# A change to a kernel

A Trainium2 kernel in raw Bass. Each change is traced through the code before it is run; then its result is given, and at the end why.

## The inputs

From the reference program:

~~~python
kernel_name = 'mk_prb_d1_jaxref_r4_4993da'
_drawn_inputs = setup_inputs
def setup_inputs(seed: int=0):
    np.random.seed(seed)
    _w = jnp.asarray
    def _L0_attn_setup():
        import jax, jax.numpy as jnp
        import numpy as np
        EMBED_DIM = 256
        NUM_HEADS = 16
        HEAD_DIM = EMBED_DIM // NUM_HEADS
        LN_EPS = 1e-05
        def _layernorm(x, g, b):
            mu = jnp.mean(x, axis=-1, keepdims=True)
            var = jnp.mean(jnp.square(x - mu), axis=-1, keepdims=True)
            return (x - mu) * jax.lax.rsqrt(var + LN_EPS) * g + b
        key = jax.random.key(seed)
        ks = jax.random.split(key, 5)
        N, L, C = (32, 577, EMBED_DIM)
        x = jax.random.normal(ks[0], (N, L, C), dtype=jnp.float32)
        ln1_g = jnp.ones((C,), dtype=jnp.float32)
        ln1_b = jnp.zeros((C,), dtype=jnp.float32)
        w_in = jax.random.normal(ks[1], (3 * C, C), dtype=jnp.float32) * C ** (-0.5)
        b_in = jax.random.normal(ks[2], (3 * C,), dtype=jnp.float32) * 0.02
        w_out = jax.random.normal(ks[3], (C, C), dtype=jnp.float32) * C ** (-0.5)
        b_out = jax.random.normal(ks[4], (C,), dtype=jnp.float32) * 0.02
        return {'x': x, 'ln1_g': ln1_g, 'ln1_b': ln1_b, 'w_in': w_in, 'b_in': b_in, 'w_out': w_out, 'b_out': b_out}
    _L0_attn_in = _L0_attn_setup()
    def _L0_ffn_setup():
        import jax, jax.numpy as jnp
        import numpy as np
        EMB = 256
        FF = 4 * EMB
        def _ternary(w):
            scale = jnp.maximum(jnp.mean(jnp.abs(w)), 1e-08)
            w_t = jnp.clip(jnp.round(w / scale), -1.0, 1.0)
            return w + jax.lax.stop_gradient(w_t - w)
        key = jax.random.key(seed)
        kx, k1, k2, kb1, kb2 = jax.random.split(key, 5)
        x = jax.random.normal(kx, (4, 512, EMB), dtype=jnp.float32)
        lim1 = 1.0 / np.sqrt(EMB)
        lim2 = 1.0 / np.sqrt(FF)
        W1 = jax.random.uniform(k1, (FF, EMB), jnp.float32, -lim1, lim1)
        b1 = jax.random.uniform(kb1, (FF,), jnp.float32, -lim1, lim1)
        W2 = jax.random.uniform(k2, (EMB, FF), jnp.float32, -lim2, lim2)
        b2 = jax.random.uniform(kb2, (EMB,), jnp.float32, -lim2, lim2)
        return {'x': x, 'W1': W1, 'b1': b1, 'W2': W2, 'b2': b2}
    _L0_ffn_in = _L0_ffn_setup()
    _d = {'L0_attn_x': _L0_attn_in['x'], 'L0_attn_ln1_g': _L0_attn_in['ln1_g'], 'L0_attn_ln1_b': _L0_attn_in['ln1_b'], 'L0_attn_w_in': _L0_attn_in['w_in'], 'L0_attn_b_in': _L0_attn_in['b_in'], 'L0_attn_w_out': _L0_attn_in['w_out'], 'L0_attn_b_out': _L0_attn_in['b_out'], 'L0_ffn_W1': _L0_ffn_in['W1'], 'L0_ffn_b1': _L0_ffn_in['b1'], 'L0_ffn_W2': _L0_ffn_in['W2'], 'L0_ffn_b2': _L0_ffn_in['b2']}
    _x0 = _d['L0_attn_x']
    _d['L0_attn_x'] = jax.random.normal(jax.random.fold_in(jax.random.key(seed), 1), (2, 2048, 256), dtype=_x0.dtype)
    del _x0
    return _d
def setup_inputs(seed=0):
    import zlib
    import numpy as np
    out = dict(_drawn_inputs(seed))
    spreads = {'L0_attn_ln1_g': (1.0, 0.6), 'L0_attn_ln1_b': (0.0, 0.8)}
    factors = {'L0_attn_w_in': 8.0,
     'L0_attn_b_in': 8.0,
     'L0_attn_w_out': 8.0,
     'L0_attn_b_out': 64.0,
     'L0_ffn_b1': 25.32,
     'L0_ffn_b2': 64.0}
    for name, (base, spread) in spreads.items():
        noise = np.random.default_rng([zlib.crc32(name.encode()), seed]).standard_normal(out[name].shape)
        drawn = base * np.exp(spread * noise) if base else spread * noise
        out[name] = jnp.asarray(drawn.astype(out[name].dtype))
    for name, factor in factors.items():
        out[name] = (out[name] * factor).astype(out[name].dtype)
    return out
~~~

## The kernel

This version passes the check below. Parts that the changes do not touch are left out, as marked.

~~~python
from contextlib import ExitStack
import concourse.bass as bass
from concourse import mybir
F32 = mybir.dt.float32
F16 = mybir.dt.float16
I32 = mybir.dt.int32
ALU = mybir.AluOpType
ACT = mybir.ActivationFunctionType
AX = mybir.AxisListType
ds = bass.ds
P = 128
EPS = 1e-5
BANK = 512
ROT = 3
ROWS = 48
KROWS = 50
TILE = 64
TOP = 2.0 ** 12
SHIFT = 2.0 ** 15
EXPONENT = 0x7F800000
XS = 256.0
HTOP = 2.0 ** 14
AHEAD = 2
STEPS = 4
WARM = 16
PERIOD = "BBAPBBAPBBAPBBAP"
def wait(eng, sem, value):
    if not isinstance(value, int) or value > 0:
        eng.wait_ge(sem, value)
def attention_ffn(nc, x, cols, rows, w_qv, w_o, w_1, w_2, ident, out):
    NB, L, C = x.shape
    FF = w_1.shape[1] // (C // P)
    D = 16
    H = C // D
    NH = NB * H
    KC = C // P
    KF = FF // P
    NBLK = L // P
    NCH = L // BANK
    TG = BANK // P
    NT = NB * L // P
    NG = NT // TG
    HC = P // D
    NPER = NBLK // 2
    NA = NBLK * (NCH // 2)
    NE = NBLK * NCH
    W = 2 * BANK
    HALF = BANK // 2
    SCALE = 1.0 / float(D) ** 0.5
    assert NCH == 4 and NB == 2 and NH > 2 * ROT
    x_v = x.rearrange("b (g p t) c -> (b g) p t c", t=TG, p=P)
    out_v = out.rearrange("b (g p t) c -> (b g) p t c", t=TG, p=P)
    q_dram = nc.dram_tensor("q_parts", (2, C, NB * L), F16, kind="Internal").ap()
    o_dram = nc.dram_tensor("o_heads", (NH, NCH, 2 * D, BANK), F32, kind="Internal").ap()
    f_dram = nc.dram_tensor("norm_factors", (NG, BANK), F32, kind="Internal").ap()
    r_dram = nc.dram_tensor("o_recip", (NH, NCH, BANK), F32, kind="Internal").ap()
    ctx = ExitStack()
    with ctx:
        def sb(name, shape, dt=F32):
            return ctx.enter_context(nc.sbuf_tensor(name, shape, dt))
        def sem(name):
            return ctx.enter_context(nc.semaphore(name))
# ... lines 63 to 68 left out
        w1 = sb("w1", [P, KC * FF])
        w2 = sb("w2", [P, KF * C])
        w1t = sb("w1_ternary", [P, KC, FF], F16)
        w2t = sb("w2_ternary", [P, KF, C], F16)
        idf = sb("ident_f32", [P, P])
        idh = sb("ident_f16", [P, P], F16)
        ones = sb("ones", [P, P])
        col = sb("columns", [P, 3 * KC + KF])
        g_col, b_col, bq_col = (col[:, n * KC:(n + 1) * KC] for n in range(3))
        b1_col = col[:, 3 * KC:3 * KC + KF]
        row = sb("rows", [P, 4, C])
        bq_row, bv_row, bo_row, b2_row = (row[:, n, :] for n in range(4))
        bias_row = sb("bias_row", [P, C])
        wabs = sb("wabs", [P, 2])
        b1abs = sb("b1_abs", [P, KF + 1])
        thr = sb("thr", [P, 2])
        half = sb("half", [P, 2])
# ... lines 86 to 135 left out
        qp = sb("q_split", [P, KC, 2, BANK], F16)
        hid = sb("hidden", [P, KF, BANK])
        below = below_sb[:, :, :].rearrange("p i n -> p (i n)")
        scratch = [scr[:, n, :].rearrange("p (k c) -> p k c", k=KC) for n in range(4)]
        absq, absv, wqs, wvs = scratch
        wos, abso = absq, absv
        hp = [w[:, :].bitcast(F16).rearrange("p (f n) -> p f n", f=KF) for w in (w1, w2)]
        resid = sb("resid", [P, NT, C])
        v_all = sb("v_all", [P, NT, C])
# ... lines 145 to 155 left out
        def flat(t):
            return t[:, :, :].rearrange("p a b -> p (a b)")
        def f32(t, n):
            return flat(t).bitcast(F32)[:, n * BANK:(n + 1) * BANK]
# ... lines 160 to 165 left out
        NTILE = NT0 + NCH
        HR = P - D
        o_tile = [below_sb[:, n, :] for n in range(4)]
        r_tile = [scr[:, n, :] for n in range(4)]
        o_rest = [flat(t)[0:HR, n * BANK:(n + 1) * BANK] for t in (xn, qt) for n in range(2)]
        r_rest = [f32(t, n)[0:HR, :] for t in (w1t, w2t) for n in range(2)]
        on = [hid[:, n, :].bitcast(F16).rearrange("p (s n) -> p s n", s=2) for n in range(NT0)] + [x1, x2] + on_k
        on_rest = [scr[0:HR, n, :].bitcast(F16).rearrange("p (s n) -> p s n", s=2) for n in range(NCH)]
        o_last = [qp[:, k, :, :].rearrange("p s n -> p (s n)").bitcast(F32) for k in range(2)]
        def o_parts(g, k):
            if g < NCH:
                return on[KC * g + k]
            return on_rest[g - NCH] if k else on[NT0 + g - NCH]
        ps = ctx.enter_context(nc.psum_tensor("ps", [P, 8 * BANK], F32))
        def bank(b, n=1):
            return ps[:, b * BANK:(b + n) * BANK]
        tr_x = [bank(0), bank(1)]
        pq = [bank(4), bank(5)]
        pf = [bank(6), bank(7)]
        bound_q, bound_v, b_wv = pq[0][:, 0:C], pq[0][:, C:2 * C], pq[1][:, 0:C]
        total = [pf[0][:, 0:1], tr_x[0][:, 0:1]]
        bound_o = tr_x[1][:, 0:C]
        b_wq, sum_b1 = pq[1][:, C:C + KC], pq[1][:, C + KC:C + KC + 1]
# ... lines 189 to 192 left out
        py = [bank(2), bank(3)]
# ... lines 194 to 231 left out
        s_h = sem("hidden_psum")
        s_g = sem("gelu_done")
        s_h1 = sem("hidden_part1")
        s_h2 = sem("hidden_part2")
        s_f = sem("ffn_psum")
        s_ra = sem("resid_ffn_added")
        s_ld = [sem(f"head_loaded{i}") for i in range(ROT)]
# ... lines 239 to 272 left out
        BETWEEN = (1, 3, 5)
        EARLY = 6
        def tile(c):
            return TILE * (c % 2)
        def a_step(eng, h, v, a):
            pair = pa[a % 2]
            wait(eng, s_r, NA * h + a - 1)
            blk = a // 2
            for j in range(2):
                c = 2 * (a % 2) + j
                r = tile(c)
                mm = eng.matmul(pair[:, j * BANK:(j + 1) * BANK], key[v][r:r + ROWS, blk * P:(blk + 1) * P],
                                qry[v][r:r + ROWS, c * BANK:(c + 1) * BANK], start=True, stop=True)
            mm.then_inc(s_a, 1)
        MAX_AT = 56
        EVAC_AT = 3
        TURNS = NE + 1
        assert ROT * TURNS % len(pb) == 0
        def ring_bank(k, i, last):
            return pb[(TURNS * k + i + (i >= MAX_AT and not last)) % len(pb)]
        def max_bank(k):
            return pb[(TURNS * ((k + ROT - 1) % ROT) + MAX_AT) % len(pb)][:, 0:P // 2].bitcast(F16)
        def max_transpose(eng, h, k):
            eng.wait_ge(s_mp, 2 * h + 2)
            wait(eng, s_e, NE * (h - 1) + MAX_AT - len(pb) + 1)
            eng.transpose(max_bank(k)[0:2 * NBLK, 0:P], max_split[:, :, :].rearrange("p s k -> p (s k)"), idh[:, :]).then_inc(s_mt, 1)
        def pv_half(eng, h, kb, x):
            whole = kb in (0, NBLK - 1)
            if whole and x == 0:
                return
            if x == 0 or whole:
# ... lines 304 to 306 left out
                if kb == 0:
                    wait(eng, s_o, h)
            c0, c1 = (0, BANK) if whole else (x * HALF, (x + 1) * HALF)
            for c in range(NCH):
                mm = eng.matmul(pv[32 * c:32 * c + 2 * D, c0:c1], vst[:, kb, :],
                                prob[kb % 2][:, c * BANK + c0:c * BANK + c1], start=(kb == 0), stop=(kb == NBLK - 1))
            if x:
                mm.then_inc(s_pv, 1)
        def b_chunk(eng, h, v, kb, c):
            i = NCH * kb + c
# ... lines 317 to 320 left out
            elif MAX_AT <= i < MAX_AT + len(pb) - 1:
                eng.wait_ge(s_e, NE * h + i - len(pb) + 2)
            else:
                wait(eng, s_e, NE * h + i - len(pb) + 1)
            r = tile(c)
            eng.matmul(ring_bank(v, i, False), key[v][r:r + KROWS, kb * P:(kb + 1) * P],
                       qry[v][r:r + KROWS, c * BANK:(c + 1) * BANK], start=True, stop=True).then_inc(s_b, 1)
        def pe_head(eng, j, k):
            h = j * ROT + k
            first = h == 0
            left = NH - 1 - h
            i, kb, x = 0, -1, 0
            for q in range(NPER):
                steps = iter([(1 if q + AHEAD < NPER else 2, STEPS * ((q + AHEAD) % NPER) + n) for n in range(STEPS)])
                for what in PERIOD:
                    if what == "B":
# ... lines 337 to 340 left out
                    elif what == "P":
                        if kb >= 0:
                            pv_half(eng, h, kb, x)
                        elif not first:
                            pv_half(eng, h - 1, NBLK - 1, x)
                        kb, x = kb + x, 1 - x
                    else:
                        ahead, a = next(steps)
                        if left >= ahead:
# ... lines 350 to 352 left out
        def last_at(n):
            return [m for m in range(NBLK) if min(m // TG * TG + TG + 1 + m % TG, NBLK) == n]
        def last_chunk(eng, i):
            h, v = NH - 1, (NH - 1) % ROT
            kb, c = i % NBLK, i // NBLK
            if i == 0:
                eng.wait_ge(s_mr, 32 * (h + 1))
            eng.wait_ge(s_e, NE * h + i - len(pb) + 1)
            r = tile(i)
            eng.matmul(ring_bank(v, i, True), key[v][r:r + KROWS, kb * P:(kb + 1) * P],
                       qry[v][r:r + KROWS, c * BANK:(c + 1) * BANK], start=True, stop=True).then_inc(s_b, 1)
        def pv_block(eng, n):
            h, c, k0 = NH - 1, n // TG, n % TG * NCH
            eng.wait_ge(s_e, NE * h + NCH * (n + 1))
            if n == 0 or n == 2:
                eng.wait_ge(s_vs, 2 * h + 1 + n // 2)
            if k0 == 0:
                eng.wait_ge(s_o, h + max(0, c - 1))
            for j in range(NCH):
                mm = eng.matmul(pv_last[c % 2][32 * j:32 * j + 2 * D, :], vst[:, k0 + j, :],
                                prob[n % 2][:, j * BANK:(j + 1) * BANK], start=(k0 == 0), stop=(k0 == NBLK - NCH))
            mm.then_inc(s_pv, 1)
        def project(eng, n, j):
            g, t = n // 2, 2 * (n % 2) + j
            if j == 0:
                if n == 0:
                    eng.wait_ge(s_op, 1)
                if g < NCH:
                    eng.wait_ge(s_on, 3 * KC * (g + 1))
                else:
                    eng.wait_ge(s_on, 3 * (NT0 + g - NCH + 1))
                    eng.wait_ge(s_kn, g - NCH + 1)
                wait(eng, s_yd, n - 1)
            terms = [(k, a, b) for k in range(KC) for a, b in ((0, 0), (1, 0), (0, 1))]
            for m, (k, a, b) in enumerate(terms):
                rows = HR if g >= NCH and k else P
                mm = eng.matmul(py[n % 2][:, j * C:(j + 1) * C], o_parts(g, k)[0:rows, a, t * P:(t + 1) * P],
                                wop[0:rows, b, k, :], start=(m == 0), stop=(m == len(terms) - 1))
            if j:
                mm.then_inc(s_y, 1)
        def project_last(eng, m):
            c, t = m // TG, m % TG
            eng.wait_ge(s_o, NH + c)
            if m < 3 * TG:
                wait(eng, s_ld2, m)
            eng.matmul(pl[m][:, 0:C + 1], o_last[c % 2][:, t * P:(t + 1) * P], wl[:, :], start=True, stop=True).then_inc(s_yl, 1)
        def pe_last(eng):
            eng.wait_ge(s_r, NA * NH)
            eng.wait_ge(s_wl, 16 * 2 * NCH)
            for n in range(NBLK):
                for j in range(2):
                    last_chunk(eng, NCH * n + j)
                if n:
                    pv_block(eng, n - 1)
                else:
                    pv_half(eng, NH - 2, NBLK - 1, 1)
                for j in range(2, NCH):
# ... lines 410 to 417 left out
        NPC = 4
        block = ctx.enter_context(nc.Block())
        @block.sync
        def _(sp):
            def load_x(g):
                sp.dma_start(resid[:, g * TG:(g + 1) * TG, :], x_v[g]).then_inc(s_x[g], 16)
# ... lines 424 to 428 left out
            def store_factors(g):
                sp.wait_ge(s_fc, 2 * (g + 1))
                sp.dma_start(f_dram[g].rearrange("(t p) -> p t", p=P), f_col[:, g % 2, :], allow_slow_non_contiguous=True).then_inc(s_fs, 16)
            def load_factors(g):
                sp.wait_ge(s_fs, 16 * (g + 1))
                wait(sp, s_qf, KC * g)
                sp.dma_start(f_row[:, :], f_dram[g:g + 1, :].to_broadcast((P, BANK))).then_inc(s_fl, 16)
# ... lines 436 to 451 left out
            def store_q(g):
                if g + 1 < NG:
                    load_factors(g + 1)
                sp.wait_ge(s_q2, KC * (g + 1))
                for k in range(KC):
                    sp.dma_start(q_dram[:, k * P:(k + 1) * P, g * BANK:(g + 1) * BANK].rearrange("s p n -> p s n"),
                                 qp[:, k, :, :]).then_inc(s_qs, 16)
                if g + 2 < NG:
                    store_factors(g + 2)
            def load_head(h, v):
                b, hh = h // H, h % H
                src = q_dram[:, ds(hh * D, D), ds(b * L, L)]
                for r in (0, TILE):
                    sp.dma_start(key[v][r:r + 2 * D, :], src).then_inc(s_ld[v], 16)
                    sp.dma_start(key[v][r + 2 * D:r + 3 * D, :], src[0]).then_inc(s_ld[v], 16)
                    sp.dma_start(qry[v][r:r + 2 * D, :], src[0:1].to_broadcast((2, D, L))).then_inc(s_ld[v], 16)
                    sp.dma_start(qry[v][r + 2 * D:r + 3 * D, :], src[1]).then_inc(s_ld[v], 16)
            def max_rows_in(h, v):
                sp.wait_ge(s_mc, h + 1)
                for r in (0, TILE):
                    sp.dma_start(qry[v][r + ROWS:r + KROWS, :].rearrange("s (k p) -> s k p", p=P), max_rows[:, :]).then_inc(s_mr, 16)
            def store_o(h):
                sp.wait_ge(s_o, h + 1)
                sp.dma_start(o_dram[h].rearrange("c r n -> (c r) n"), o_sb[:, :]).then_inc(s_os, 16)
# ... lines 476 to 486 left out
            def sums_in(n):
                h0, h1 = pieces[n]
                sp.wait_ge(s_os, 16 * h1)
                sp.dma_start(sums[n], o_dram[h0:h1, :, D, :].rearrange("h c n -> (h c) n")).then_inc(s_sl, 16)
            def recip_out(n):
                h0, h1 = pieces[n]
                sp.wait_ge(s_rc, n + 1)
                sp.dma_start(r_dram[h0:h1].rearrange("h c n -> (h c) n"), rsum[n]).then_inc(s_rw, 16)
            def load_pair(j):
                sp.wait_ge(s_rw, 16 if KC * j < NT0 else 32)
                wait(sp, s_on, 3 * 2 * (j - 1))
                for n in range(2 * j, 2 * j + 2):
                    h0, c = (n % KC * HC, n // KC) if n < NT0 else (H, n - NT0)
                    sp.dma_start(o_tile[n % 4], o_dram[h0:h0 + HC, c, 0:D, :]).then_inc(s_ol[j % 2], 16)
                    sp.dma_start(r_tile[n % 4],
                                 r_dram[h0:h0 + HC, c:c + 1, :].to_broadcast((HC, D, BANK))).then_inc(s_ol[j % 2], 16)
            def load_rest(j, t, src):
                sp.dma_start(t, src).then_inc(s_kl[j], 16)
            PIECE_AT = {H + 1: 0, H + HC + 1: 1}
            PAIR_AT = {H + 4 + j: j for j in range(NT0 // 2)}
# ... lines 507 to 528 left out
            for g in range(NG):
                rows = [(0, TG)] if g + 1 < NG else [(t, t + 1) for t in range(TG)]
                sp.wait_ge(s_yd, 2 * (g + 1))
                for t0, t1 in rows:
                    wait(sp, s_ld2, TG * (g - NCH) + t1 if g >= NCH else 0)
                    sp.dma_start(out_v[g][:, t0:t1, :], resid[:, g * TG + t0:g * TG + t1, :]).then_inc(s_out, 16)
            sp.wait_ge(s_out, 16 * (NG - 1 + TG))
        @block.gpsimd
        def _(pool):
            sets = [(expo[:, :, :], -0.5), (vst[:, :, :], 1.0), (unit[:, :], 1.0 / SHIFT),
                    (key[0][TILE // 2:TILE, :], SHIFT)]
            for n, (dst, value) in enumerate(sets):
                pool.memset(dst, value).then_inc(s_pc, 1)
                pool.wait_ge(s_pc, n + 1)
            pool.memset(wl[:, :], 0.0).then_inc(s_wz, 1)
            def rsqrt(g):
                pool.wait_ge(s_ln, 4 * g + 3)
                pool.tensor_tensor(rstd[:, :, :], veps[:, :, :], expo[:, :, :], ALU.pow).then_inc(s_rs, 1)
            rsqrt(0)
            pool.wait_ge(s_row, 16)
            pool.tensor_tensor(bias_row[:, :], bo_row, b2_row, ALU.add).then_inc(s_row, 1)
            for g in range(1, NG):
                rsqrt(g)
            def add_bias(g):
                pool.wait_ge(s_ra, 2 * (g + 1))
                for t in range(g * TG, (g + 1) * TG):
                    last = pool.tensor_tensor(resid[:, t, :], resid[:, t, :], bias_row[:, :], ALU.add)
                last.then_inc(s_xb, 1)
            def stage(h, n):
                b, hh = h // H, h % H
                k0 = n * NBLK // 2
                pool.tensor_copy(vst[:, k0:k0 + NBLK // 2, 0:D],
                                 v_all[:, ds(b * NBLK + k0, NBLK // 2), ds(hh * D, D)]).then_inc(s_vs, 1)
            def split_max(h):
                pool.wait_ge(s_m, h + 1)
                wait(pool, s_mt, h)
                pool.tensor_tensor(max_split[:, 0, :], neg_max[:, :], unit[:, :], ALU.mult)
                pool.tensor_tensor(max_rest[:, :], neg_max[:, :], unit[:, :], ALU.mult).then_inc(s_mp, 1)
                pool.wait_ge(s_mp, 2 * h + 1)
                pool.tensor_tensor(max_split[:, 1, :], max_rest[:, :], max_split[:, 0, :], ALU.subtract).then_inc(s_mp, 1)
            pool.wait_ge(s_vd, 2 * NG // NB)
            stage(0, 0)
            stage(0, 1)
            split_max(0)
            pool.wait_ge(s_row, 17)
            for g in range(NG):
                add_bias(g)
            pool.wait_ge(s_vd, 2 * NG)
            def normalise(j):
                pool.wait_ge(s_ol[j % 2], 64 * (j // 2 + 1))
                for n in range(2 * j, 2 * j + 2):
                    o = o_tile[n % 4]
                    pool.tensor_tensor(o, o, r_tile[n % 4], ALU.mult).then_inc(s_on, 1)
                    pool.wait_ge(s_on, 3 * n + 1)
                    pool.tensor_copy(on[n][:, 0, :], o).then_inc(s_on, 1)
                    pool.wait_ge(s_on, 3 * n + 2)
                    pool.tensor_tensor(on[n][:, 1, :], o, on[n][:, 0, :], ALU.subtract).then_inc(s_on, 1)
            PAIR_AT = {H + 5 + j: j for j in range(NT0 // 2)}
            PAIR_AT.update({H + HC + 5 + j: NT0 // 2 + j for j in range((NTILE - NT0) // 2)})
            for h in range(1, NH):
                pool.wait_ge(s_pv, NBLK * h - NBLK // 2)
                stage(h, 0)
                split_max(h)
                pool.wait_ge(s_pv, NBLK * h)
                stage(h, 1)
                if h in PAIR_AT:
                    normalise(PAIR_AT[h])
        @block.vector
        def _(dve):
            dve.memset(ones[:, :], 1.0).then_inc(s_c, 1)
            def ternary(j, src, dst):
# ... lines 600 to 603 left out
                dve.wait_ge(s_wd, n + 1)
                dve.tensor_scalar(half[:, j:j + 1], thr[:, j:j + 1], 0.5, None, ALU.mult)
                dve.tensor_scalar(nhalf[:, j:j + 1], thr[:, j:j + 1], -0.5, None, ALU.mult).then_inc(s_wd, 1)
                dve.wait_ge(s_wd, n + 2)
                dve.tensor_scalar(below, src[:, :], nhalf[:, j:j + 1], None, ALU.is_lt).then_inc(s_wd, 1)
                dve.wait_ge(s_wd, n + 3)
                dve.scalar_tensor_tensor(out=dst[:, :, :].rearrange("p k n -> p (k n)"), in0=src[:, :],
                                         scalar=half[:, j:j + 1], in1=below, op0=ALU.is_gt,
                                         op1=ALU.subtract).then_inc(s_wd, 1)
            def stats_of(g):
# ... lines 614 to 624 left out
                wait(dve, s_rs, g)
                dve.tensor_scalar(veps[:, 0, :], mv[:, :, 1], EPS, None, ALU.add)
                dve.tensor_scalar(veps[:, 1, :], mv[:, :, 1], 1.0 + EPS, EPS * EPS, ALU.mult, ALU.add).then_inc(s_ln, 1)
            def norm(g):
# ... lines 629 to 640 left out
            def second_parts(g):
                dve.wait_ge(s_tr, g + 1)
                for k in range(KC):
                    dve.wait_ge(s_x1, KC * g + k + 1)
                    dve.scalar_tensor_tensor(out=x2[:, k, :], in0=tr_x[k], scalar=XS, in1=x1[:, k, :],
                                             op0=ALU.mult, op1=ALU.subtract).then_inc(s_x2, 1)
            def q_split(g):
                dve.wait_ge(s_fl, 16 * (g + 1))
                for k in range(KC):
                    dve.wait_ge(s_q, KC * g + k + 1)
                    dve.tensor_tensor(qt[:, k, :], pq[k], f_row[:, :], ALU.mult).then_inc(s_qf, 1)
                wait(dve, s_qs, 16 * KC * g)
                for k in range(KC):
                    dve.wait_ge(s_qa, KC * g + k + 1)
                    dve.scalar_tensor_tensor(out=qp[:, k, 1, :], in0=qt[:, k, :], scalar=sbq_col[:, k:k + 1], in1=qp[:, k, 0, :],
                                             op0=ALU.add, op1=ALU.subtract).then_inc(s_q2, 1)
            def value(g, j):
                dve.wait_ge(s_v, 2 * g + j + 1)
                for t in range(2):
                    last = dve.scalar_tensor_tensor(out=v_all[:, g * TG + 2 * j + t, :], in0=pq[j][:, t * C:(t + 1) * C],
                                                    scalar=f_col[:, g % 2, 2 * j + t:2 * j + t + 1], in1=bvs[:, :],
                                                    op0=ALU.mult, op1=ALU.add)
                last.then_inc(s_vd, 1)
            def add_ffn(g, j):
                r = resid[:, g * TG + 2 * j:g * TG + 2 * j + 2, :]
                dve.wait_ge(s_f, 2 * g + j + 1)
                dve.scalar_tensor_tensor(out=r, in0=pf[j].rearrange("p (t c) -> p t c", c=C), scalar=hu[:, 0:1], in1=r,
                                         op0=ALU.mult, op1=ALU.add).then_inc(s_ra, 1)
            def reach_of_q():
                dve.wait_ge(s_abs, 1)
                dve.tensor_tensor(reach[:, :], gabs[:, :], babs[:, :], ALU.add).then_inc(s_sg, 1)
                dve.wait_ge(s_sg, 1)
                for k in range(KC):
                    dve.tensor_scalar(b_rep[:, k, :], ones[:, :], b_col[:, k:k + 1], None, ALU.mult)
                    last = dve.tensor_scalar(reach_rep[:, k, :], ones[:, :], reach[:, k:k + 1], None, ALU.mult)
                last.then_inc(s_sg, 1)
            def sigma():
# ... lines 678 to 682 left out
                dve.tensor_reduce(bound[:, 0:1], bound_row[:, :], AX.X, ALU.max)
                dve.tensor_scalar(bound[:, 1:2], sum_b1, float(C), None, ALU.add)
                dve.tensor_reduce(bound[:, 2:3], vbound_row[:, :], AX.X, ALU.max).then_inc(s_sg, 1)
                dve.wait_ge(s_sg, 4)
# ... lines 687 to 689 left out
                dve.wait_ge(s_sg, 5)
                dve.tensor_scalar(floor2[:, :].bitcast(I32), bound[:, :].bitcast(I32), EXPONENT, None,
                                  ALU.bitwise_and).then_inc(s_sg, 1)
                dve.wait_ge(s_sg, 6)
                dve.reciprocal(inv2[:, :], floor2[:, :])
                dve.tensor_scalar(hu[:, :], floor2[:, 1:2], 1.0 / HTOP, None, ALU.mult)
                dve.tensor_scalar(vun[:, :], floor2[:, 2:3], 1.0 / HTOP, None, ALU.mult)
                dve.tensor_scalar(unsig[:, :], floor2[:, 0:1], 1.0 / TOP, None, ALU.mult).then_inc(s_sg, 1)
                dve.wait_ge(s_sg, 7)
                dve.tensor_scalar(gq_col[:, :], g_col, inv2[:, 0:1], TOP, ALU.mult, ALU.mult)
                dve.tensor_scalar(gv_col[:, :], g_col, inv2[:, 2:3], HTOP, ALU.mult, ALU.mult)
                dve.tensor_scalar(sbq_col[:, :], bqe_col[:, :], inv2[:, 0:1], TOP, ALU.mult, ALU.mult)
                dve.tensor_scalar(hs[:, :], inv2[:, 1:2], HTOP, None, ALU.mult)
                dve.tensor_scalar(vsc[:, :], inv2[:, 2:3], HTOP, None, ALU.mult)
                dve.tensor_scalar(esc[:, :], unsig[:, :], unsig[:, 0:1], SCALE, ALU.mult, ALU.mult).then_inc(s_sg, 1)
                dve.wait_ge(s_sg, 8)
                dve.tensor_scalar(bvs[:, :], bv_sum[:, :], vsc[:, 0:1], None, ALU.mult).then_inc(s_sg, 1)
            def out_scale():
                dve.wait_ge(s_ob, 1)
                dve.tensor_reduce(obound[:, :], bound_o, AX.X, ALU.max).then_inc(s_od, 1)
                dve.wait_ge(s_od, 1)
                dve.tensor_scalar(obound[:, :], obound[:, :], 2.0 ** -40, 2.0 ** 60, ALU.max, ALU.min).then_inc(s_od, 1)
                dve.wait_ge(s_od, 2)
                dve.tensor_scalar(ofloor[:, :].bitcast(I32), obound[:, :].bitcast(I32), EXPONENT, None,
                                  ALU.bitwise_and).then_inc(s_od, 1)
                dve.wait_ge(s_od, 3)
                dve.reciprocal(oinv[:, :], ofloor[:, :])
                dve.tensor_scalar(yun[:, :], ofloor[:, :], vun[:, 0:1], 1.0 / HTOP, ALU.mult, ALU.mult).then_inc(s_od, 1)
                dve.wait_ge(s_od, 4)
                dve.tensor_scalar(osc[:, :], oinv[:, :], HTOP, None, ALU.mult).then_inc(s_od, 1)
            def results(g, rows=None):
                for i in range(KF // 2):
                    if rows and i:
                        rows(2 if g == NG - 1 else 1)
                    if i == KF // 2 - 1:
                        value(g, 0)
                    dve.wait_ge(s_h1, KF // 2 * g + i + 1)
                    if g == 0 and i == 0:
                        dve.wait_ge(s_wd, 8)
                    dve.scalar_tensor_tensor(out=hp[1][:, 2 * i:2 * i + 2, :], in0=hid[:, 2 * i:2 * i + 2, :],
                                             scalar=hs[:, 0:1], in1=hp[0][:, 2 * i:2 * i + 2, :],
                                             op0=ALU.mult, op1=ALU.subtract).then_inc(s_h2, 1)
            def max_step(h, a):
                if a == 0:
                    wait(dve, s_m, h)
                dve.wait_ge(s_a, NA * h + a + 1)
                dve.tensor_reduce(part_max[:, a // 2, a % 2:a % 2 + 1], pa[a % 2], AX.X, ALU.max).then_inc(s_r, 1)
            def split_max(h):
                dve.wait_ge(s_r, NA * (h + 1))
                wait(dve, s_mp, 2 * h)
                dve.tensor_reduce(neg_max[:, :], part_max[:, :, :], AX.X, ALU.max, negate=True).then_inc(s_m, 1)
            stats_of(0)
            reach_of_q()
            norm(0)
            sigma()
            second_parts(0)
            dve.wait_ge(s_wqs, KC + 1)
            dve.tensor_tensor(wqp[:, 1, :, :], wqs, wqp[:, 0, :, :], ALU.subtract).then_inc(s_wqp, 1)
            ternary(0, w1, w1t)
            stats_of(1)
            dve.wait_ge(s_wvs, KC + 1)
            dve.tensor_tensor(wvp[:, 1, :, :], wvs, wvp[:, 0, :, :], ALU.subtract).then_inc(s_wvp, 1)
            q_split(0)
            norm(1)
            dve.wait_ge(s_id, 16)
            dve.tensor_copy(idh[:, :], idf[:, :]).then_inc(s_idh, 1)
            ternary(1, w2, w2t)
            out_scale()
            results(0)
            steps = iter([(0, a) for a in range(NA)] + [(1, a) for a in range(2)])
            def first_rows(n):
                for _ in range(n):
                    max_step(*next(steps))
            for g in range(1, NG - 1):
                second_parts(g)
                stats_of(g + 1)
                value(g - 1, 1)
                if g == 1:
                    dve.wait_ge(s_ow, KC + 1)
                    dve.tensor_tensor(wop[:, 1, :, :], wos, wop[:, 0, :, :], ALU.subtract).then_inc(s_op, 1)
                norm(g + 1)
                for j in range(2):
                    add_ffn(g - 1, j)
                q_split(g)
                results(g, first_rows if g >= NG // NB else None)
            g = NG - 1
            second_parts(g)
            value(g - 1, 1)
            add_ffn(g - 1, 0)
            first_rows(EARLY)
            add_ffn(g - 1, 1)
            q_split(g)
            results(g, first_rows)
            value(g, 1)
            first = EARLY + 2 * (KF // 2 - 1) + (NG - 1 - NG // NB) * len(BETWEEN)
            first_rows(TG * KF // 4)
            add_ffn(g, 0)
            first_rows(NA - first - TG * KF // 4)
            split_max(0)
            first_rows(2)
            add_ffn(g, 1)
            def recip(n):
                dve.wait_ge(s_sl, 16 * (n + 1))
                dve.reciprocal(rsum[n], sums[n]).then_inc(s_rc, 1)
            for h in range(1, NH):
                for a in range(2 if h == 1 else 0, NA):
                    max_step(h, a)
                split_max(h)
                if h in (H + 3, H + HC + 3):
                    recip(0 if h < H + HC else 1)
            def add_y(n, lasts):
                r = resid[:, 2 * n:2 * n + 2, :]
                dve.wait_ge(s_y, n + 1)
                dve.wait_ge(s_xb, n // 2 + 1)
                wait(dve, s_ld2, lasts)
                dve.scalar_tensor_tensor(out=r, in0=py[n % 2].rearrange("p (t c) -> p t c", c=C), scalar=yun[:, 0:1], in1=r,
                                         op0=ALU.mult, op1=ALU.add).then_inc(s_yd, 1)
            def normalise_rest(j):
                o = o_rest[j]
                dve.wait_ge(s_kl[j], 32)
                dve.wait_ge(s_on, 3 * NTILE)
                dve.tensor_tensor(o, o, r_rest[j], ALU.mult).then_inc(s_kp, 1)
                dve.wait_ge(s_kp, 2 * j + 1)
                dve.tensor_copy(on_rest[j][:, 0, :], o).then_inc(s_kp, 1)
                dve.wait_ge(s_kp, 2 * j + 2)
                dve.tensor_tensor(on_rest[j][:, 1, :], o, on_rest[j][:, 0, :], ALU.subtract).then_inc(s_kn, 1)
            def add_last(m, adds):
                dve.wait_ge(s_yl, m + 1)
                dve.reciprocal(r_last[:, m:m + 1], pl[m][:, C:C + 1]).then_inc(s_lr, 1)
                dve.wait_ge(s_lr, m + 1)
                dve.wait_ge(s_yd, adds)
                r = resid[:, NT // NB + m, :]
                dve.scalar_tensor_tensor(out=r, in0=pl[m][:, 0:C], scalar=r_last[:, m:m + 1], in1=r,
                                         op0=ALU.mult, op1=ALU.add).then_inc(s_ld2, 1)
            lasts = 0
            for n in range(NBLK):
                add_y(n, lasts)
                if n == 0:
                    recip(2)
                if NCH <= n < 2 * NCH:
                    normalise_rest(n - NCH)
                for m in last_at(n):
                    add_last(m, n + 1)
                    lasts += 1
            for m in last_at(NBLK):
                add_last(m, NBLK)
        @block.scalar
        def _(act):
            act.dma_start(idf[:, :], ident).then_inc(s_id, 16)
            act.dma_start(col[:, :], cols).then_inc(s_col, 16)
            act.dma_start(w1[:, :], w_1).then_inc(s_w[0], 16)
            act.dma_start(row[:, :, :].rearrange("p n c -> p (n c)"), rows.to_broadcast((P, 4 * C))).then_inc(s_row, 16)
            act.wait_ge(s_c, 1)
            act.activation(ready[:, :], ones[:, 0:1], ACT.Gelu)
            def abs_sum(j, w):
                act.wait_ge(s_w[j], 16)
                act.activation(hid[:, KF // 2 * j:KF // 2 * (j + 1), :].rearrange("p f n -> p (f n)"), w[:, :], ACT.Abs,
                               accum_out=wabs[:, j:j + 1]).then_inc(s_wa, 1)
            act.wait_ge(s_col, 16)
            act.activation(gabs[:, :], g_col, ACT.Abs, scale=float(C) ** 0.5)
            act.activation(babs[:, :], b_col, ACT.Abs)
            act.activation(b1abs[:, 0:KF], b1_col, ACT.Abs, accum_out=b1abs[:, KF:KF + 1]).then_inc(s_abs, 1)
            act.wait_ge(s_wqv, 16)
            act.activation(absq, wq, ACT.Abs)
            act.activation(absv, wv, ACT.Abs).then_inc(s_abs, 1)
            act.wait_ge(s_row, 16)
            act.activation(bv_abs[:, :], bv_row, ACT.Abs)
            act.activation(bq_abs[:, :], bq_row, ACT.Abs).then_inc(s_abs, 1)
            abs_sum(0, w1)
            def scaled(w, col, out, part, s):
                for k in range(KC):
                    act.activation(out[:, k, :], w[:, k, :], ACT.Identity, scale=col[:, k:k + 1]).then_inc(s, 1)
                act.wait_ge(s, KC)
                act.activation(part[:, 0, :, :], out, ACT.Copy).then_inc(s, 1)
            def group(g, first):
                act.wait_ge(s_tr, g + 1)
                wait(act, s_h, KF * g)
                wait(act, s_v, 2 * g)
                for k in range(KC):
                    act.activation(x1[:, k, :], tr_x[k], ACT.Copy, scale=XS).then_inc(s_x1, 1)
                if first:
                    act.wait_ge(s_sg, 8)
                    scaled(wq, gq_col, wqs, wqp, s_wqs)
                    scaled(wv, gv_col, wvs, wvp, s_wvs)
                    abs_sum(1, w2)
                    act.wait_ge(s_wo, 16)
                    act.activation(abso, wo[:, :, :], ACT.Abs).then_inc(s_oa, 1)
                else:
                    if g == 1:
                        act.wait_ge(s_od, 5)
                        for k in range(KC):
                            act.activation(wos[:, k, :], wo[:, k, :], ACT.Identity, scale=osc[:, 0:1]).then_inc(s_ow, 1)
                        act.wait_ge(s_ow, KC)
                        act.activation(wop[:, 0, :, :], wos, ACT.Copy).then_inc(s_ow, 1)
                    act.wait_ge(s_q2, KC * g)
                    act.wait_ge(s_qs, 16 * KC * g)
                for k in range(KC):
                    act.wait_ge(s_qf, KC * g + k + 1)
                    act.activation(qp[:, k, 0, :], qt[:, k, :], ACT.Identity, bias=sbq_col[:, k:k + 1]).then_inc(s_qa, 1)
                wait(act, s_h2, KF // 2 * g)
                for f in range(KF):
                    act.wait_ge(s_h, KF * g + f + 1)
                    act.activation(hid[:, f, :], pf[f % 2], ACT.Gelu, scale=1.0 / XS, bias=b1_col[:, f:f + 1]).then_inc(s_g, 1)
                    if f % 2:
                        if first and f == 1:
                            act.wait_ge(s_wd, 4)
                        act.wait_ge(s_g, KF * g + f + 1)
                        act.activation(hp[0][:, f - 1:f + 1, :], hid[:, f - 1:f + 1, :], ACT.Identity,
                                       scale=hs[:, 0:1]).then_inc(s_h1, 1)
            group(0, True)
            for g in range(1, NG):
                group(g, False)
            def evacuate(h):
                act.wait_ge(s_pv, NBLK * (h + 1))
                wait(act, s_os, 16 * h)
                act.activation(o_sb[:, :], pv, ACT.Copy).then_inc(s_o, 1)
            def copy_max(h, k):
                act.wait_ge(s_mt, h + 1)
                wait(act, s_mr, 32 * h)
                act.activation(max_rows[:, :], max_bank(k)[0:2 * NBLK, 0:P], ACT.Copy).then_inc(s_mc, 1)
            def evacuate_last(c):
                act.wait_ge(s_pv, NBLK * (NH - 1) + TG * (c + 1))
                wait(act, s_yl, TG * (c - 1))
                act.activation(o_last[c % 2], pv_last[c % 2], ACT.Copy).then_inc(s_o, 1)
            def head(h, k, first=False, last=False):
                for i in range(NE):
                    kb, c = i // NCH, i % NCH
                    act.wait_ge(s_b, NE * h + i + 1)
                    if c == 0 and not (first and kb < 2):
                        act.wait_ge(s_pv, NBLK * h + kb - 1)
                    act.activation(prob[kb % 2][:, c * BANK:(c + 1) * BANK], ring_bank(k, i, last), ACT.Exp,
                                   scale=exp_scale).then_inc(s_e, 1)
                    if i == EVAC_AT and not first:
                        evacuate(h - 1)
                    if i == MAX_AT - 1 and not last:
                        copy_max(h + 1, (k + 1) % ROT)
                    if last and c == NCH - 1 and kb % TG == 0 and kb:
                        evacuate_last(kb // TG - 1)
            exp_scale = act.alloc_register("exp_scale")
            act.reg_load(exp_scale, esc[0:1, 0:1].bitcast(I32))
            copy_max(0, 0)
            head(0, 0, first=True)
            for h in range(1, NH):
                head(h, h % ROT, last=h == NH - 1)
            evacuate_last(TG - 1)
        @block.tensor
        def _(pe):
            def ffn_down(g, t, between=None):
                for f in range(KF):
                    for i in range(2):
                        mm = pe.matmul(pf[t // 2][:, (t % 2) * C:(t % 2 + 1) * C], hp[i][:, f, t * P:(t + 1) * P],
                                       w2t[:, f, :], start=(f == 0 and i == 0), stop=(f == KF - 1 and i == 1))
                    if f == KF - 1 and t % 2:
                        mm.then_inc(s_f, 1)
                    if between and f % 2:
                        between()
            def abs_total(j):
                pe.wait_ge(s_wa, j + 1)
                pe.matmul(total[j], ones[:, :], wabs[:, j:j + 1], start=True, stop=True).then_inc(s_wp, 1)
            def part_products(out, rows, cols, n):
                terms = [(k, i, j) for k in range(KC) for i, j in ((0, 0), (0, 1), (1, 0))]
                for m, (k, i, j) in enumerate(terms):
                    mm = pe.matmul(out, rows(k, i, j), cols(k, i, j), start=(m == 0), stop=(m == len(terms) - 1))
                return mm
            xp = (x1, x2)
            def values(g, j):
                if g == 0:
                    pe.wait_ge(s_wvp, 1)
                pe.wait_ge(s_qf, KC * g + j + 1)
                for t in range(2 * j, 2 * j + 2):
                    mm = part_products(pq[j][:, (t % 2) * C:(t % 2 + 1) * C],
                                       lambda k, i, n: xp[n][:, k, t * P:(t + 1) * P],
                                       lambda k, i, n: wvp[:, i, k, :], C)
                mm.then_inc(s_v, 1)
            def group(g, between=None, between_down=None):
                pe.wait_ge(s_ln, 4 * g + 4)
                wait(pe, s_x2, KC * g)
                if g == 1:
                    pe.wait_ge(s_wd, 5)
                    pe.wait_ge(s_od, 1)
                wait(pe, s_r, max(0, g - NG // NB) * len(BETWEEN))
                for k in range(KC):
                    for t in range(TG):
                        mm = pe.transpose(tr_x[k][:, t * P:(t + 1) * P], xn[:, t, k * P:(k + 1) * P], idf[:, :])
                mm.then_inc(s_tr, 1)
                first = g == 0
                if first:
                    abs_total(0)
                    pe.wait_ge(s_wqp, 1)
                    pe.wait_ge(s_sg, 9)
                else:
                    values(g - 1, 1)
                    pe.wait_ge(s_h2, KF // 2 * g)
                    for t in range(TG):
                        ffn_down(g - 1, t, between_down if t >= TG // 2 else None)
                wait(pe, s_vd, 2 * g)
                pe.wait_ge(s_x2, KC * (g + 1))
                for o in range(KC):
                    mm = part_products(pq[o], lambda k, i, n: wqp[:, i, k, o * P:(o + 1) * P],
                                       lambda k, i, n: xp[n][:, k, :], BANK)
                    mm.then_inc(s_q, 1)
                if first:
                    pe.wait_ge(s_wd, 4)
                for f in range(KF):
                    if f < 2:
                        wait(pe, s_ra, 2 * (g - 1) + f + 1)
                    else:
                        pe.wait_ge(s_g, KF * g + f - 1)
                    for k in range(KC):
                        for i, part in enumerate(xp):
                            mm = pe.matmul(pf[f % 2], w1t[:, k, f * P:(f + 1) * P], part[:, k, :],
                                           start=(k == 0 and i == 0), stop=(k == KC - 1 and i == 1))
                    mm.then_inc(s_h, 1)
                    if first and f == 1:
                        abs_total(1)
                        pe.wait_ge(s_oa, 1)
                        for k in range(KC):
                            mm = pe.matmul(bound_o, ones[:, :], abso[:, k, :], start=(k == 0), stop=(k == KC - 1))
                        mm.then_inc(s_ob, 1)
                    if f == 3:
                        values(g, 0)
                    if between and (f in BETWEEN or (g == NG - 1 and f > 1)):
                        between()
            pe.wait_ge(s_c, 1)
            for n in range(WARM):
                pe.matmul(pf[1][:, 0:P], ones[:, :], ones[:, :], start=True, stop=True)
            pe.wait_ge(s_abs, 2)
            pe.wait_ge(s_sg, 2)
            for out, rows, cols in ((bound_q, reach_rep, absq), (bound_v, reach_rep, absv), (b_wv, b_rep, wv)):
                for k in range(KC):
                    pe.matmul(out, rows[:, k, :], cols[:, k, :], start=(k == 0), stop=(k == KC - 1))
            for o in range(KC):
                for k in range(KC):
                    pe.matmul(b_wq[:, o:o + 1], wq[:, k, o * P:(o + 1) * P], b_col[:, k:k + 1], start=(k == 0), stop=(k == KC - 1))
            pe.matmul(sum_b1, ones[:, :], b1abs[:, KF:KF + 1], start=True, stop=True).then_inc(s_qb, 1)
            pe.wait_ge(s_id, 16)
            group(0)
            steps = iter([(0, a) for a in range(NA)] + [(1, a) for a in range(2)])
            def first_a():
                h, a = next(steps, (None, None))
                if h is None:
                    return
                if a == 0:
                    pe.wait_ge(s_ld[h], 128)
                a_step(pe, h, h, a)
            def first_a_early(calls=iter(range(TG * KF // 4))):
                n = next(calls)
                if n == 0:
                    pe.wait_ge(s_x2, KC * NG)
                if n < EARLY:
                    first_a()
            for g in range(1, NG - 1):
                if g == NG // NB:
                    pe.wait_ge(s_pad, 16 * (2 * ROT - 1))
                group(g, first_a if g >= NG // NB else None)
            group(NG - 1, first_a, first_a_early)
            values(NG - 1, 1)
            pe.wait_ge(s_h2, KF // 2 * NG)
            for t in range(TG):
                ffn_down(NG - 1, t, first_a)
            pe.wait_ge(s_idh, 1)
            pe.wait_ge(s_vd, 2 * NG)
            max_transpose(pe, 0, 0)
            for a in range(2, STEPS * AHEAD):
                a_step(pe, 1, 1, a)
            pe.wait_ge(s_ra, 2 * NG)
            pe_head(pe, 0, 0)
            for h in range(1, NH - 1):
                pe_head(pe, h // ROT, h % ROT)
            pe_last(pe)
def kernel(L0_attn_x, L0_attn_ln1_g, L0_attn_ln1_b, L0_attn_w_in, L0_attn_b_in, L0_attn_w_out, L0_attn_b_out,
           L0_ffn_W1, L0_ffn_b1, L0_ffn_W2, L0_ffn_b2):
    import numpy as np
    import concourse.bacc as bacc
    from concourse.bass_utils import run_bass_kernel_spmd
    c = L0_attn_x.shape[2]
    def array(a):
        return np.ascontiguousarray(np.asarray(a))
    def columns(v):
        return array(np.asarray(v).reshape(-1, P).T)
    w_in, b_in = np.asarray(L0_attn_w_in), np.asarray(L0_attn_b_in)
    def by_rows(w):
        return array(np.asarray(w).T.reshape(-1, P, w.shape[0]).transpose(1, 0, 2).reshape(P, -1))
    arrays = {
        "x": array(L0_attn_x),
        "cols": array(np.concatenate([columns(L0_attn_ln1_g), columns(L0_attn_ln1_b), columns(b_in[0:c]), columns(L0_ffn_b1)], axis=1)),
        "rows": array(np.concatenate([b_in[0:c], b_in[2 * c:3 * c], np.asarray(L0_attn_b_out), np.asarray(L0_ffn_b2)])[None, :]),
        "w_qv": array(np.concatenate([by_rows(w_in[0:c]), by_rows(w_in[2 * c:3 * c])], axis=1)), "w_o": by_rows(np.asarray(L0_attn_w_out)),
        "w_1": by_rows(np.asarray(L0_ffn_W1)), "w_2": by_rows(np.asarray(L0_ffn_W2)),
        "ident": np.eye(P, dtype=np.float32),
    }
    nc = bacc.Bacc("TRN2", target_bir_lowering=False, num_devices=1)
    args = [nc.dram_tensor(f"in_{n}", a.shape, mybir.dt.from_np(a.dtype), kind="ExternalInput").ap()
            for n, a in arrays.items()]
    out = nc.dram_tensor("out", tuple(L0_attn_x.shape), F32, kind="ExternalOutput").ap()
    attention_ffn(nc, *args, out)
    r = run_bass_kernel_spmd(nc, [{f"in_{n}": a for n, a in arrays.items()}], core_ids=[0])
    return r.results[0]["out"]
~~~

## The check

Each version is built for the chip and then run in the instruction-level simulator with its race detector on. The run must end, and the outputs must be finite and agree with the reference within bounds. A version can fail by a data race, a semaphore race, a deadlock, NaN or inf, wrong values, a read of memory that it has not written, or a refusal by the build. The simulator fills memory that was never written with NaN and refuses most reads of bytes that still belong to an earlier tile.

## Change 1, to the kernel above

~~~diff
--- before.py
+++ after.py
@@ -775,18 +775,19 @@
             g = NG - 1
             second_parts(g)
             value(g - 1, 1)
+            first_rows(KF // 2)
             add_ffn(g - 1, 0)
-            first_rows(EARLY)
+            first_rows(EARLY - KF // 2)
             add_ffn(g - 1, 1)
             q_split(g)
             results(g, first_rows)
             value(g, 1)
             first = EARLY + 2 * (KF // 2 - 1) + (NG - 1 - NG // NB) * len(BETWEEN)
-            first_rows(TG * KF // 4)
+            first_rows(NA - first)
+            split_max(0)
+            first_rows(1)
             add_ffn(g, 0)
-            first_rows(NA - first - TG * KF // 4)
-            split_max(0)
-            first_rows(2)
+            first_rows(1)
             add_ffn(g, 1)
             def recip(n):
                 dve.wait_ge(s_sl, 16 * (n + 1))
@@ -934,15 +935,20 @@
             evacuate_last(TG - 1)
         @block.tensor
         def _(pe):
-            def ffn_down(g, t, between=None):
+            def ffn_down(g, tiles, between=None):
+                if 0 in tiles:
+                    pe.wait_ge(s_g, KF * (g + 1))
                 for f in range(KF):
-                    for i in range(2):
-                        mm = pe.matmul(pf[t // 2][:, (t % 2) * C:(t % 2 + 1) * C], hp[i][:, f, t * P:(t + 1) * P],
-                                       w2t[:, f, :], start=(f == 0 and i == 0), stop=(f == KF - 1 and i == 1))
-                    if f == KF - 1 and t % 2:
-                        mm.then_inc(s_f, 1)
-                    if between and f % 2:
-                        between()
+                    if 0 in tiles and f % 2 == 0:
+                        pe.wait_ge(s_h2, KF // 2 * g + f // 2 + 1)
+                    for t in tiles:
+                        for i in range(2):
+                            mm = pe.matmul(pf[t // 2][:, (t % 2) * C:(t % 2 + 1) * C], hp[i][:, f, t * P:(t + 1) * P],
+                                           w2t[:, f, :], start=(f == 0 and i == 0), stop=(f == KF - 1 and i == 1))
+                        if f == KF - 1 and t % 2:
+                            mm.then_inc(s_f, 1)
+                        if between and f % 2:
+                            between()
             def abs_total(j):
                 pe.wait_ge(s_wa, j + 1)
                 pe.matmul(total[j], ones[:, :], wabs[:, j:j + 1], start=True, stop=True).then_inc(s_wp, 1)
@@ -979,9 +985,9 @@
                     pe.wait_ge(s_sg, 9)
                 else:
                     values(g - 1, 1)
-                    pe.wait_ge(s_h2, KF // 2 * g)
-                    for t in range(TG):
-                        ffn_down(g - 1, t, between_down if t >= TG // 2 else None)
+                    ffn_down(g - 1, (0, 2))
+                    ffn_down(g - 1, (1,), between_down)
+                    ffn_down(g - 1, (3,), between_down)
                 wait(pe, s_vd, 2 * g)
                 pe.wait_ge(s_x2, KC * (g + 1))
                 for o in range(KC):
@@ -1044,9 +1050,8 @@
                 group(g, first_a if g >= NG // NB else None)
             group(NG - 1, first_a, first_a_early)
             values(NG - 1, 1)
-            pe.wait_ge(s_h2, KF // 2 * NG)
-            for t in range(TG):
-                ffn_down(NG - 1, t, first_a)
+            for tiles in ((0, 2), (1,), (3,)):
+                ffn_down(NG - 1, tiles, first_a)
             pe.wait_ge(s_idh, 1)
             pe.wait_ge(s_vd, 2 * NG)
             max_transpose(pe, 0, 0)
~~~

### Trace

1. The diff, hunk by hunk.
   - DVE tail, top: `first_rows(EARLY)` becomes 4 rows before `add_ffn(g - 1, 0)` and 2 after it (s_a, s_r, pa, s_f, s_ra).
   - DVE tail, bottom: 8 rows, add, 3 rows, `split_max(0)`, 2 rows, add becomes 11 rows, `split_max(0)`, 1 row, add, 1 row, add (part_max, neg_max, s_m, pf).
   - PE `ffn_down`: takes a tuple of tiles, loops f outside t, waits s_g, then s_h2 once per even f (pf banks 6 and 7, hp, w2t).
   - PE `group`: full s_h2 wait dropped; tiles (0,2), then 1, then 3, with `between_down` on the last two.
   - PE tail: the same order, with `first_a` on all three calls.

2. Constants from the shapes: C=256, L=2048, NB=2, so KC=2, KF=8, TG=4, NG=8, NBLK=16, NA=32, and the q-chunk count NCH=4. `first` = 6 + 2·3 + 3·3 = 21.

3. Does the interleaving of tiles 0 and 2 break accumulation? The target is `pf[t // 2][:, (t % 2) * C:...]`. Tile 0 goes to bank 6 columns 0:256, tile 2 to bank 7 columns 0:256. The Trainium skill's PSUM page says a start clears has_written bits over the 2 KiB bank by quadrant, and leaves data. Two open groups in different banks do not meet. Tile 1 starts in bank 6 after tile 0 has stopped; tile 3 starts in bank 7 after tile 2 has stopped. The cleared bits belong to finished sums whose data stays.

4. Are pf banks free when tiles 0 and 2 start? The old wait on all s_h2 implied all gelus were done. The new one is `pe.wait_ge(s_g, KF * (g + 1))`. For g-1=0 that is 8: gelu f=6 (bank 6) and f=7 (bank 7) have both completed. ACT adds eight per group, so for group 7 the value 64 is the total. Earlier add_ffn reads were covered by the s_ra waits at f<2 of the hidden matmuls.

5. Is hp ready per f? ACT writes `hp[0][:, f - 1:f + 1, :]` and raises s_h1; DVE waits s_h1 at `KF // 2 * g + i + 1`, writes `hp[1][:, 2 * i:2 * i + 2, :]`, raises s_h2. PE at f=0 of group 0 waits s_h2≥1, covering f=0 and 1; at f=6 waits 4, covering 6 and 7. For group 7, f=0 waits 29 and f=6 waits 32. Calls (1,) and (3,) carry no wait, but come after the final s_h2 value on the same PE stream. For w2t, group 0's first s_h2 follows DVE's `wait_ge(s_wd, 8)`, so f=0 is ordered after the ternary result. `ternary` is partly left out; that wait is printed.

6. What does s_f mean now? It is raised on f=7 of odd t: tile 1 then tile 3. At tile 1's increment, tiles 0, 2 and 1 are done, as the skill's tensor page has matmuls complete in program order. `add_ffn(g,0)` reads pf[0], complete. While DVE reads bank 6, PE writes bank 7 with tile 3. The second increment covers pf[1]. The next writer of pf[0] waits s_ra.

7. Group 7, early a-steps. Groups 4, 5 and 6 issue 3 each, so steps 0..8 are out. `first_a_early` runs 4 times in tile 1 (f=1,3,5,7) and 4 in tile 3, of which n<6 act: steps 9..12, then 13, 14. n=0 waits s_x2≥16, which `second_parts(7)` supplies on DVE before any of these rows; its s_x1 needs ACT's s_v≥14, and values(6,1) was issued earlier on PE.
   DVE: rows 9..12, add_ffn(6,0), rows 13, 14, add_ffn(6,1). Step 11 needs s_r≥10, given by row 9. Step 12 needs s_r≥11, given by row 10, and is issued after tile 1's s_f increment. Step 13 needs s_r≥12, step 14 needs 13, both from before the add. PE in tile 3 therefore never needs add_ffn(6,0), and DVE's add needs only s_f=13.

8. Group 7, f-loop: between acts at f=1..7, giving steps 15..21. DVE's `results` consumes 15..20 in pairs, as before. Then values(7,1) and `ffn_down(7, (0,2), first_a)`: two calls per odd f. Tile 0 at f=1 is step 22, needing s_r≥21, that is rows 0..20; these precede the last s_h2 on DVE and do not depend on PE's present position. Tile 2 at f=1 is step 23, needing row 21, which follows the whole of `results(7)` and value(7,1). Does that wait close a cycle? value(7,1) needs s_v=16, already issued; the last s_h2 needs ACT gelu 7, whose s_h was issued. No link leads back to ffn_down.
   Steps 24..29 follow by f=7.

9. Tail: tile 1 calls give steps 30, 31, (1,0), (1,1). (1,0) at f=5 needs s_r≥31; (1,1) at f=7 needs 32, after the s_f=15 increment. DVE does rows 21..31, `split_max(0)` at s_r≥32, row (1,0) with s_a≥33, add_ffn(7,0) with s_f≥15, row (1,1), add_ffn(7,1) with s_f≥16. Before s_f=15 PE needs from DVE only s_r≥31, given by row 30, which DVE does before add_ffn(7,0). Total rows 21+11+2=34 equals the steps iterator; later `first_a` calls return. The next loop begins h=1 at a=2, with s_r=34, consistent.

10. part_max: row (1,0) overwrites it after split_max(0) read it; `wait(dve, s_m, h)` with h=1 orders that.

11. Moving split_max(0) ahead of add_ffn(7,0) removes an implied order: PE's `max_transpose(pe, 0, 0)` waits s_mp≥2, which came from s_m after that add. Could max_bank(0) be pf[0]? It is `pb[(65·2+56) % len(pb)]`. The pb and pa lines are left out. Four banks go to pa and one to pv, leaving three, so 186 % 3 = 0 points at pb[0]. The printed `pe.wait_ge(s_vd, 2 * NG)` directly before the transpose guards reads of pq (banks 4, 5), and `pe.wait_ge(s_ra, 2 * NG)` guards pf only before pe_head. That indicates pb[0] is a pq bank. If it were bank 6, the transpose could meet add_ffn(7,0); the printed waits speak against it, though not conclusively.

12. a_steps (1,2) and (1,3) after the transpose need s_r 33 and 34: rows (1,0) and (1,1), with add_ffn(7,0) between, whose s_f was raised. (1,4) needs row (1,2), after add_ffn(7,1), whose s_f=16 is raised before. Head 1's load is needed slightly earlier relative to s_ra, but the printed load_head waits on none of it; its call site is left out.

13. Weighing: accumulation, operand readiness, bank reuse and the DVE/PE lockstep all close with numbers. No new operand shape or engine appears. The riskiest access is the max transpose now unordered with add_ffn(7,0), closed by the s_vd wait that marks its bank as pq. The forecast is a pass.

Verdict before the run: it passes the check (chance of passing: 85 in 100).

### Result

The version passed the check. It also gave the right result on a Trainium2 chip.

## Why change 1 passed

A near version failed with a data race:

~~~text
PsumBankConflict: PSUM bank conflict (core 0): PE WRITE(ps) and the earlier Activation READ(ps) both use PSUM bank 6, partitions 0-31, and nothing orders them: the earlier instruction is Activation instruction #35 and engine PE is only synchronized with Activation instructions through #33.
Prior Instruction I-4066 : ACT Activation wait:S[hidden_psum]>=7 out=[dt.float32@hidden_set+3072:[[4096, 128], [1, 512]]] in=[dt.float32@ps_set+3072:[[4096, 128], [1, 512]], dt.float32@columns_set+12:[[14, 128], [1, 1]], 0.00390625, 0] func=ActivationFunctionType.Gelu  update:S[gelu_done]++1
[cut]
~~~

From that version to this one:

~~~diff
--- before.py
+++ after.py
@@ -937,4 +937,6 @@
         def _(pe):
             def ffn_down(g, tiles, between=None):
+                if 0 in tiles:
+                    pe.wait_ge(s_g, KF * (g + 1))
                 for f in range(KF):
                     if 0 in tiles and f % 2 == 0:
~~~

The place most likely to break is the first write of `ffn_down` into `pf[0]`, bank 6, now that PE no longer waits for all of `s_h2`. Without the added wait on `s_g`, at f=0 of group 0 it waits only `s_h2` ≥ 1, which covers the operands in `hp`, not the destination bank. PE's own hidden loop waits `KF * g + f - 1`, at most `s_g` ≥ 6 for f=7, so gelus 6 and 7 may still be reading banks 6 and 7.

The near version shows exactly that. Activation #35 waits `hidden_psum` ≥ 7 and writes `hidden_set+3072`, which is 6·512: gelu f=6 of group 0, reading bank 6. PE was synchronised only through #33, likely gelu 5, as `s_g` ≥ 6 would give. The cut message does not print PE's instruction; it is likely tile 0's first matmul.

The added `pe.wait_ge(s_g, KF * (g + 1))` asks for 8 there, so both gelus have finished. In the kernel before the change, `pe.wait_ge(s_h2, KF // 2 * g)` protected the banks, because the last `s_h1` follows gelu 7. The deciding rule, that two engines may not touch one PSUM bank and quadrant unordered, is in the message and in the Trainium skill's PSUM page.

The trace in hindsight. The forecast was right. Step 4 decided it: the dropped `s_h2` wait also freed banks 6 and 7, and the `s_g` wait of 8 (64 for group 7) replaces it. Recounted: `first` 21, 11 rows before `split_max(0)`, 34 rows in all, `s_h2` 29 and 32, `s_f` 13 and 15, max bank index 186.

Step 13 named the max transpose as the riskiest access, closed by an inference about `pb` whose lines are left out; steps 11 and 12 rest partly on such lines. The near run shows the sharper risk was the one step 4 had closed. The pass settles, for the simulator, the doubts over the max bank and the head load.

To carry over. When a wait for all operands is split into waits per piece, check what else the full wait ordered: here, that another engine had finished reading the destination PSUM banks.
